# A change to a kernel

A Trainium2 kernel in Tile for eight cores. Each change is traced through the code before it is run; then its result is given, and at the end why.

## The inputs

From the reference program:

~~~python
kernel_name = 'mk_prb_d1_jaxref_r8_58dbd1'
~~~

The reference program's inputs, by name, type and shape, before any split over the cores:

~~~text
L0_attn_x: bfloat16 [16, 512, 128]
L0_attn_ln_g: bfloat16 [128]
L0_attn_ln_b: bfloat16 [128]
L0_attn_Wq: bfloat16 [128, 128]
L0_attn_bq: bfloat16 [128]
L0_attn_Wk: bfloat16 [128, 128]
L0_attn_bk: bfloat16 [128]
L0_attn_Wv: bfloat16 [128, 128]
L0_attn_bv: bfloat16 [128]
L0_ffn_router_w: bfloat16 [8, 128]
L0_ffn_expert_bias: bfloat16 [8]
L0_ffn_w1: bfloat16 [8, 256, 128]
L0_ffn_w3: bfloat16 [8, 256, 128]
L0_ffn_w2: bfloat16 [8, 128, 256]
L0_ffn_sw1: bfloat16 [2, 256, 128]
L0_ffn_sw3: bfloat16 [2, 256, 128]
L0_ffn_sw2: bfloat16 [2, 128, 256]
~~~

## The kernel

This version passes the check below. Parts that the changes do not touch are left out, as marked.

~~~python
import ml_dtypes
import numpy as np
from concourse import mybir
import concourse.bass as bass
F32 = mybir.dt.float32
BF = mybir.dt.bfloat16
I32 = mybir.dt.int32
U32 = mybir.dt.uint32
AF = mybir.ActivationFunctionType
ALU = mybir.AluOpType
AX = mybir.AxisListType
EPS = 1e-5
SHIFT = 60.0
SAFE_BOUND = 132.0
NT = 23
def input_shard_spec():
    return {"L0_attn_x": (("core_a", "core_b", "hbm"), None, None)}
def _consts():
    p = np.arange(128)
    ident = np.eye(128)
    blockones = (p[:, None] // 8 == np.arange(16)[None, :]).astype(np.float64)
    sel = np.zeros((128, 64))
    for j in range(4):
# ... lines 24 to 31 stand in the diff
    place = np.zeros((128, 4, 128))
    spare = np.zeros((128, 4))
    for i in h:
        place[i, i % 4, spare_row[i]] = 1.0
        spare[spare_row[i], i % 4] = 1.0
    bfc = np.concatenate([bfc, place.reshape(128, 512).astype(ml_dtypes.bfloat16)], axis=1)
    iota = np.tile(np.arange(8, dtype=np.float32)[None, :], (128, 1))
    e = np.arange(8)
# ... lines 40 to 46 stand in the diff
    nc = tc.nc
    out = outs[0]
    x = ins["L0_attn_x"]
# ... lines 50 to 79 stand in the diff
            nc.sync.dma_start(out=dst, in_=src, transpose=True)
        tload(w1s[:].rearrange("p t h -> p (t h)"), ins["L0_ffn_sw1"].rearrange("e h d -> (e h) d"))
        for i, n in enumerate(("L0_attn_Wq", "L0_attn_Wk", "L0_attn_Wv")):
# ... lines 83 to 96 stand in the diff
        vecs = sb.tile([128, 3], BF, name="vecs")
        for i, n in enumerate(("L0_attn_ln_g", "L0_attn_ln_b", "L0_attn_bq")):
            nc.gpsimd.dma_start(out=vecs[:, i : i + 1], in_=ins[n][:].rearrange("(p o) -> p o", o=1))
        bv = sb.tile([128, 128], BF, name="bv")
        nc.gpsimd.dma_start(
            out=bv[:], in_=ins["L0_attn_bv"][:].rearrange("(o p) -> o p", o=1).to_broadcast([128, 128])
        )
        rw_n = sb.tile([8, 128], BF, name="rw_n")
        nc.gpsimd.dma_start(out=rw_n[:], in_=ins["L0_ffn_router_w"][:, :])
        eb = sb.tile([128, 8], BF, name="eb")
        nc.gpsimd.dma_start(
            out=eb[:], in_=ins["L0_ffn_expert_bias"][:].rearrange("(o p) -> o p", o=1).to_broadcast([128, 8])
# ... lines 109 to 115 left out
        def clear_v(b, eng):
            eng.memset(vp[:, b].rearrange("p k h c -> p (k h c)").bitcast(F32), 0.0)
            eng.memset(vp[:, b, :, :, 8:9], 1.0)
# ... lines 119 to 121 left out
        bc = lambda ap, sh: ap.to_broadcast(sh)
        mv = sb.tile([128, 2, 4, 2], F32, name="mv")
        rs = sb.tile([128, 2, 2, 4], F32, name="rs")
        xn = sb.tile([128, 2, 4, 128], BF, name="xn")
# ... lines 126 to 136 left out
        def var_eps(b, kind):
            if kind:
                nc.vector.tensor_scalar(ve[:, b, 1], mv[:, b, :, 1], 1.0 + EPS, EPS * EPS, ALU.mult, ALU.add)
            else:
                nc.vector.tensor_scalar(ve[:, b, 0], mv[:, b, :, 1], EPS, None, ALU.add)
# ... lines 142 to 144 left out
        def norm_rows(b, kind, js=range(4)):
            dst = (xn, xb)[kind]
            for j in js:
                rstd = rs[:, b, kind, j : j + 1]
                if b == 0:
                    nc.vector.tensor_scalar(
                        dst[:, b, j], x_sb[:, b, j], mv[:, b, j, 0:1], rstd, ALU.subtract, ALU.mult
                    )
                else:
                    nc.gpsimd.tensor_scalar(
                        dst[:, b, j], x_sb[:, b, j], rstd, nmr[:, kind, j : j + 1], ALU.mult, ALU.add
                    )
        tps = {}
        def norm_t(b, kind, tag):
            tp = tps[b, kind] = bank(tag, BF, "tp")
            for j in range(4):
                nc.tensor.transpose(tp[:, j * 128 : j * 128 + 128], (xn, xb)[kind][:, b, j], ident)
        def norm_evac(b, kind):
            if kind == 0:
                if b == 0:
                    nc.scalar.activation(xnT[:, b], tps[b, 0][:], AF.Copy)
                else:
                    nc.vector.tensor_copy(xnT[:, b], tps[b, 0][:])
            else:
# ... lines 169 to 194 stand in the diff
            nc.vector.tensor_tensor(ggs[:, b, u], h3[:], ggs[:, b, u], ALU.mult)
        base = sb.tile([128, 2, 4, 128], F32, name="base")
        def shared_w2(b, tag, qts=range(4)):
            fp = bank(tag, name="fp")
            for qt in qts:
                for u in range(4):
                    nc.tensor.matmul(
                        fp[:, qt * 128 : qt * 128 + 128],
                        lhsT=ggs[:, b, u, qt * 128 : qt * 128 + 128],
                        rhs=w2s[:, u % 2, u // 2],
                        start=(u == 0),
                        stop=(u == 3),
# ... lines 207 to 236 stand in the diff
                    engines=[mybir.EngineType.SP],
                    min_val=0,
                    max_val=14,
# ... lines 240 to 250 stand in the diff
            w = 128 * len(tiles(g))
            for h in range(2):
                for i, k in enumerate(tiles(g)):
# ... lines 254 to 273 stand in the diff
            for i, k in enumerate(tiles(g)):
# ... lines 275 to 289 stand in the diff
                nc.gpsimd.indirect_dma_start(
                    out=yg[:, t, c],
                    out_offset=None,
                    in_=y_d[:, :],
                    in_offset=bass.IndirectOffsetOnAxis(ap=s_u[:, c, t : t + 1], axis=0),
                )
        def combine(t):
            for c in range(2):
                bt = base[:, t // 4, t % 4]
                nc.vector.scalar_tensor_tensor(bt, yg[:, t, c], wch[:, c, t : t + 1], bt, ALU.mult, ALU.add)
# ... lines 300 to 308 left out
        def q_part(b, tag):
            pq = bank(tag, name="pq")
            nc.tensor.matmul(pq[:], lhsT=wqkv[:, 0], rhs=xaT[:, b], start=True, stop=True)
            ps["q", b] = pq
        def q_evac(b):
            if b == 0:
                nc.scalar.activation(qT[:, b], ps["q", b][:], AF.Identity, bias=bqs[:], scale=8.0**-0.5)
            else:
                nc.vector.tensor_scalar(qT[:, b], ps["q", b][:], vecs[:, 2:3], 8.0**-0.5, ALU.add, ALU.mult)
        def q_copies(b):
            nc.sync.dma_start(out=qx[:, :, b], in_=qT[:, b].unsqueeze(1).to_broadcast([128, 3, 512]))
        def k_part(b, tag):
            pk = bank(tag, name="pk")
            nc.tensor.matmul(pk[:], lhsT=wqkv[:, 1], rhs=xaT[:, b], start=True, stop=True)
            ps["k", b] = pk
        def k_evac(b):
            nc.vector.tensor_scalar(
                kT[:, b], ps["k", b][:], 1.0, 0.0, ALU.mult, ALU.add, accum_out=nkb[:, b : b + 1]
            )
            nc.vector.tensor_scalar(nkb[:, b : b + 1], nkb[:, b : b + 1], -1.0 / 512, None, ALU.mult)
        def k_centre(b):
            eng = nc.vector
            eng.tensor_scalar(kc[:, b], kT[:, b], 1.0, nkb[:, b : b + 1], ALU.mult, ALU.add)
        def k_mask(b, gs):
            for g in gs:
                if b or g == 0:
                    nc.vector.tensor_scalar(
                        kg[:, g, b], kT[:, b], nkb[:, b : b + 1], kmask[:, g : g + 1], ALU.add, ALU.mult
                    )
                else:
                    nc.gpsimd.tensor_scalar(kg[:, g, b], kc[:, b], kmask[:, g : g + 1], 0.0, ALU.mult, ALU.add)
        def v_part(b, tag):
            pv = psB.tile([128, 4, 128], F32, name="pv", tag=tag)
            for kt in range(4):
                nc.tensor.matmul(
                    pv[:, kt], lhsT=xaT[:, b, kt * 128 : kt * 128 + 128], rhs=wqkv[:, 2], start=True, stop=True
                )
            ps["v", b] = pv
        def v_evac(b):
            nc.vector.tensor_tensor(
                vp[:, b, :, :, 0:8],
                ps["v", b][:].rearrange("p k (h d) -> p k h d", d=8),
                bc(bv[:].rearrange("p (h d) -> p h d", d=8).unsqueeze(1), [128, 4, 16, 8]),
                ALU.add,
            )
        rt = {}
        def router_a(tag):
            rp = bank(tag, BF, "rp")
            nc.tensor.transpose(rp[:, 0:8], rw_n[:], ident[0:8, 0:8])
            rt["rwT"] = sb.tile([128, 8], BF, name="rwT")
            nc.vector.tensor_copy(rt["rwT"][:], rp[:, 0:8])
        def router_mm(tag):
            rwT = rt["rwT"]
            lp = rt["lp"] = psB.tile([128, 9, 8], F32, name="lp", tag=tag)
# ... lines 363 to 366 left out
        def router_steps():
            lp = rt["lp"]
# ... lines 369 to 371 left out
            yield
# ... lines 373 to 375 left out
            nc.vector.tensor_tensor(t1[:], bc(mu, S), bc(ls[:, 8:9], S), ALU.mult)
            yield
            nc.vector.tensor_tensor(lg[:], ls[:, 0:8], t1[:], ALU.subtract)
            yield
            nc.vector.tensor_tensor(
                lg[:].rearrange("p (b j) e -> p b j e", b=2),
                lg[:].rearrange("p (b j) e -> p b j e", b=2),
                bc(rs[:, :, 0].unsqueeze(3), [128, 2, 4, 8]),
                ALU.mult,
            )
            yield
            nc.vector.tensor_tensor(lg[:], lg[:], bc(eb[:].unsqueeze(1), S), ALU.add)
            yield
            mx = sb.tile(S, F32, name="mx")
            ix = sb.tile(S, U32, name="ix")
            for t in range(8):
                nc.vector.max(mx[:, t], lg[:, t])
            yield
            df = rt["df"] = sb.tile([128, 8], F32, name="df")
# ... lines 395 to 397 left out
            yield
            oh = sb.tile([128, 2, 8, 8], F32, name="oh")
            iota = iota8.unsqueeze(1)
            nc.vector.tensor_tensor(oh[:, 0], bc(iota, S), bc(ix[:, :, 0:1], S), ALU.is_equal)
            nc.vector.tensor_tensor(oh[:, 1], bc(iota, S), bc(ix[:, :, 1:2], S), ALU.is_equal)
            m = sb.tile([128, 64], BF, name="m")
            flat = lambda ap: ap.rearrange("p t e -> p (t e)")
            nc.vector.tensor_tensor(m[:], flat(oh[:, 0]), flat(oh[:, 1]), ALU.add)
            yield
            rk = bank(rt["tag"], name="rk")
# ... lines 408 to 413 left out
            nc.tensor.matmul(rk[:, 0:64], lhsT=before, rhs=m[:], start=True, stop=False, skip_group_check=True)
# ... lines 415 to 420 left out
            nc.vector.tensor_scalar(nq[:], rk[:, 64:72], 1.0 / 128, None, ALU.mult)
            yield
            c88 = sb.tile(S, F32, name="c88")
            nc.vector.tensor_tensor(c88[:], bc(iota8.unsqueeze(1), S), bc(nq[:].unsqueeze(2), S), ALU.is_lt)
            te = sb.tile([128, 8], F32, name="te")
            nc.vector.tensor_reduce(te[:], c88[:], op=ALU.add, axis=AX.X)
            yield
            b88 = before8.rearrange("p (e f) -> p e f", e=8)
            nc.vector.tensor_tensor(c88[:], b88, bc(te[:].unsqueeze(1), S), ALU.mult)
            tb = sb.tile([128, 8], F32, name="tb")
            nc.vector.tensor_reduce(tb[:], c88[:], op=ALU.add, axis=AX.X)
            yield
            sl = sb.tile(S, F32, name="sl")
            rk3 = rk[:, 0:64].rearrange("p (t e) -> p t e", e=8)
            nc.vector.scalar_tensor_tensor(sl[:], bc(tb[:].unsqueeze(1), S), 128.0, rk3, ALU.mult, ALU.add)
            nc.vector.tensor_tensor(
                oh[:].rearrange("p c t e -> p c (t e)"),
                oh[:].rearrange("p c t e -> p c (t e)"),
                bc(flat(sl[:]).unsqueeze(1), [128, 2, 64]),
                ALU.mult,
            )
# ... lines 442 to 481 stand in the diff
            E8 = [1, 24, 8]
            nc.vector.tensor_tensor(ce[:], bc(ee[:].unsqueeze(1), E8), bc(iota24[0:1].unsqueeze(2), E8), ALU.is_le)
# ... lines 484 to 503 stand in the diff
            eng.tensor_tensor(sq[:, 0], qT[:, b], qT[:, b], ALU.mult)
            nc.vector.tensor_tensor(sq[:, 1], kc[:, b], kc[:, b], ALU.mult)
        def bound_mm(tag):
            np_ = bank(tag, name="np")[:, 0:128].rearrange("p (t i h) -> p t i h", t=4, i=2)
            for t in range(4):
                for i in range(2):
                    nc.tensor.matmul(
                        np_[:, t, i], lhsT=sq[:, i, t * 128 : t * 128 + 128], rhs=blk, start=True, stop=True
                    )
            bd["np"] = np_
        def bound_a():
            bd["nm"] = wk.tile([128, 32], F32, name="nm")
            nc.vector.tensor_reduce(bd["nm"][:], bd["np"].rearrange("p t i h -> p (i h) t"), op=ALU.max, axis=AX.X)
        def bound_b(tag):
            tp = bank(tag, name="nmT")[0:32, 0:128]
            nc.tensor.transpose(tp, bd["nm"][:], identf)
            bd["cm"] = wk.tile([32, 1], F32, name="cm32")
            nc.vector.tensor_reduce(bd["cm"][:], tp, op=ALU.max, axis=AX.X)
        def bound_c(tag, b):
            rp = bank(tag, name="rowp")[0:1, 0:32]
            nc.tensor.matmul(rp, lhsT=bd["cm"][:], rhs=identf[0:32, 0:32], start=True, stop=True)
            row = wk.tile([1, 32], F32, name="row")
            nc.vector.tensor_copy(row[:], rp)
            nc.vector.tensor_tensor(row[:, 0:16], row[:, 0:16], row[:, 16:32], ALU.mult)
            bm = wk.tile([1, 1], F32, name="bm")
            nc.vector.tensor_reduce(bm[:], row[:, 0:16], op=ALU.max, axis=AX.X)
# ... lines 530 to 533 left out
        def true_max(b):
            for h in range(16):
                j, g = h // 4, h % 4
                r = slice(32 * j, 32 * j + 32)
                for qt in range(4):
                    s2 = bank("m0", name="s2")
# ... lines 540 to 542 left out
                    nc.vector.tensor_reduce(cmx[:, qt, h : h + 1], s2[:], op=ALU.max, axis=AX.X)
            nc.vector.tensor_scalar(cmb[:], cmx[:], -1.0, SHIFT, ALU.mult, ALU.add)
            cp = bank("m0", BF, "cmp")[0:16, :].rearrange("h (q t) -> h q t", q=4)
            for qt in range(4):
                nc.tensor.transpose(cp[:, qt], cmb[:, qt], ident)
            nc.vector.tensor_copy(cmt[:], cp)
            for g in range(4):
                nc.vector.tensor_scalar(kg[:, g, b], kg[:, g, b], spare[:, g : g + 1], None, ALU.add)
                pl = bank("m0", name="pl")
                nc.tensor.matmul(
                    pl[:], lhsT=place[0:16, g], rhs=cmt[:].rearrange("h q t -> h (q t)"), start=True, stop=True
                )
                qd = qT[:, b] if g == 0 else qx[:, g - 1, b]
                nc.vector.scalar_tensor_tensor(qd, qd, kept[:, g : g + 1], pl[:], ALU.mult, ALU.add)
# ... lines 557 to 562 left out
        def scores_half(G, kp, split):
            qp, g = halves(G, kp)
            ss = [psS.tile([128, 2, 4, 2, 64], F32, name="s", tag="S") for _ in range(2)]
            for jps in ((1,), (0,)) if split else ((0, 1),):
# ... lines 567 to 579 left out
                for jp in jps:
                    p = ptiles[G, kp, jp] = pp.tile([128, 2, 4, 128], BF, name="p")
                    nc.scalar.activation(p[:], ss[jp][:].rearrange("k j t q p -> k j t (q p)"), AF.Exp, bias=-SHIFT)
        def redo_scores(G, kp):
            b, qh, g = groups[G]
            for j in range(4):
                r = slice(32 * j, 32 * j + 32)
                s1 = bank("m0", name="s1")
# ... lines 588 to 598 left out
        def scores(G, kp, split=False):
            b, qh, g = groups[G]
            if G >= 12:
                scores_half(G, kp, split)
                return
            ss = [psS.tile([128, 2, 2, 256], F32, name="s", tag="S") for _ in range(2)]
            for jps in ((1,), (0,)) if split else ((0, 1),):
                for k2 in range(2):
                    kt = 2 * kp + k2
                    for jp in jps:
                        for j in (2 * jp, 2 * jp + 1):
                            r = slice(32 * j, 32 * j + 32)
                            nc.tensor.matmul(
                                ss[j // 2][:, j % 2, k2],
                                lhsT=kg[r, g, b, kt * 128 : kt * 128 + 128],
                                rhs=QG(g, b, slice(qh * 256, qh * 256 + 256), r),
                                start=True,
                                stop=True,
                            )
                for jp in jps:
                    ptiles[G, kp, jp] = pp.tile([128, 2, 2, 256], BF, name="p")
                    nc.scalar.activation(ptiles[G, kp, jp][:], ss[jp][:], AF.Exp, bias=-SHIFT)
        def weighted(G, kp, jps=(0, 1)):
            b, qh, g = groups[G]
            if kp == 0 and 0 in jps:
                avt[G] = psB.tile([128, 512], F32, name="av", tag="m0")
            av = avt[G]
# ... lines 626 to 654 left out
        def av_evac(G, cols=slice(0, 256)):
            avss[G] = wk.tile([128, 256], BF, name="avs")
            nc.vector.tensor_copy(avss[G][:, cols], avt[G][:, cols])
        def finish_half(G, tag, kps=(0, 1)):
# ... lines 659 to 661 left out
            ypb = psB.tile([128, 512], F32, name="yp", tag=tag)
            yp = ypb[r, 0 : 128 * n].rearrange("p (k q c) -> p k q c", k=n, q=2)
            for i, kp in enumerate(kps):
                for q in range(2):
                    c = 128 * kp + 64 * q
                    nc.tensor.matmul(yp[:, i, q], lhsT=avss[G][:, c : c + 64], rhs=sel, start=True, stop=True)
            normalize(ypb, r, g, n)
        def normalize(ypb, r, g, n, between=None):
            yp = ypb[r, 0 : 128 * n].rearrange("p (k j c) -> p k j c", k=n, c=16)
            rc = wk.tile([128, 2, 8], F32, name="rch")
            nc.vector.reciprocal(rc[r, 0:n], yp[:, :, :, 8])
            if between:
                between()
            nc.vector.tensor_tensor(
                yall[r, 1, 2:4].rearrange("p q j g d -> p g (q j) d")[:, g : g + n],
                yp[:, :, :, 0:8],
                bc(rc[r, 0:n].unsqueeze(3), [r.stop - r.start, n, 8, 8]),
                ALU.mult,
# ... lines 680 to 692 left out
        def finish(G, tag="m1"):
            if G >= 12:
                finish_half(G, tag)
                return
            b, qh, g = groups[G]
            avs = avss.pop(G)
            ypb = psB.tile([128, 512], F32, name="yp", tag=tag)
            yp = ypb[:, 0:128].rearrange("p (q j c) -> p q j c", q=2, j=4)
            for q in range(2):
                nc.tensor.matmul(
                    yp[:, q].rearrange("p j c -> p (j c)"),
                    lhsT=avs[:, q * 128 : q * 128 + 128],
                    rhs=sel,
                    start=True,
                    stop=True,
                )
            rc = wk.tile([128, 2, 4], F32, name="rc")
            nc.vector.reciprocal(rc[:], yp[:, :, :, 8])
            qs = slice(2 * qh, 2 * qh + 2)
            nc.vector.tensor_tensor(
                yall[:, b, qs, :, g], yp[:, :, :, 0:8], bc(rc[:].unsqueeze(3), [128, 2, 4, 8]), ALU.mult
            )
        def last_add(qp, g0, g1):
            r = slice(64 * qp, 64 * qp + 64)
            merge = lambda ap: ap[r, 1, 2:4].rearrange("p q j g d -> p (q j) (g d)")[:, :, 8 * g0 : 8 * g1]
            nc.vector.tensor_tensor(
                merge(outt),
                merge(yall),
                base[r, 1, 2:4].rearrange("p q (j e) -> p (q j) e", j=4)[:, :, 8 * g0 : 8 * g1],
                ALU.add,
            )
        every = sb.tile([128, 4, 8, 256], BF, name="every")
        def send(c, r=slice(0, 128)):
            b, qh = c // 2, c % 2
            qs = slice(2 * qh, 2 * qh + 2)
            src = outt[r, b, qs].rearrange("p q j g d -> p (q j g d)")
            if c < 3:
                nc.vector.tensor_tensor(
                    src,
                    yall[:, b, qs].rearrange("p q j g d -> p (q j g d)"),
                    base[:, b, qs].rearrange("p q d -> p (q d)"),
                    ALU.add,
                )
            got = every[r, c]
            name = "s%d_%d" % (c, r.start)
            with tc.collective(replica_groups=[list(range(8))], shared_outs=[got], sems=1, stream=name) as cc:
                (recv,) = cc.sems
                inc = cc.remote_dma_broadcast_einops(got, src, remote_sem=recv, repeat="R p f -> S p R f")
                cc.wait_inc(recv, inc, acquire=[got])
            ov = out.rearrange("(r b) (p h f) d -> b h p r (f d)", b=2, p=128, h=2)[b, qh, r]
            half = ov.shape[0] // 2
            for h in (slice(0, half), slice(half, 2 * half)):
                nc.sync.dma_start(out=ov[h], in_=got[h])
        def send_last():
            rs_ = [slice(64, 88), slice(88, 128)]
            src = [outt[r, 1, 2:4].rearrange("p q j g d -> p (q j g d)") for r in rs_]
            got = [every[r, 3] for r in rs_]
# ... lines 750 to 760 left out
        A, B = "m0", "m1"
        with tc.manual_schedule(engines={E.PE, E.Activation, E.DVE, E.Pool, E.SP}):
            def keep_warm(n, pool, tag):
                wm = pool.tile([128, 512], F32, name="wm", tag=tag)
                for i in range(n):
                    nc.tensor.matmul(
                        wm[:].rearrange("p (a c) -> p a c", a=4),
                        lhsT=onesb[:],
                        rhs=onesb[:].unsqueeze(1).to_broadcast([128, 4, 128]),
                        start=True,
                        stop=True,
# ... lines 772 to 777 stand in the diff
                aggr(0, j - 1)
            aggr(0, 3)
            var_eps(0, 0)
            var_eps(0, 1)
            merged = lambda t, b: t[:, b].rearrange("p k j -> p (k j)")
            nc.scalar.activation(merged(rs, 0), merged(ve, 0), AF.Sqrt)
            nc.scalar.activation(warm[:, 1:2], warm[:, 0:1], AF.Silu)
# ... lines 785 to 787 left out
            norm_t(0, 1, A)
            norm_rows(0, 0)
            norm_t(0, 0, B)
            norm_evac(0, 1)
            norm_evac(0, 0)
            nc.vector.tensor_scalar(bqs[:], vecs[:, 2:3], 8.0**-0.5, None, ALU.mult)
            k_part(0, A)
            q_part(0, "S")
            q_evac(0)
            k_evac(0)
# ... lines 798 to 804 stand in the diff
            shared_h1(0, 1)
            squares(0)
            k_mask(0, (1,))
            stat(1, 1)
            stat(1, 2)
            aggr(1, 0)
            stat(1, 3)
# ... lines 812 to 817 left out
            scores(0, 0)
            router_a(B)
            bound_mm(A)
            bound_a()
            router_mm(B)
            bound_b(A)
            rt["tag"] = B
            R = router_steps()
            step = lambda: next(R)
            step()
            bound_c(A, 0)
            step()
            scores(0, 1)
            nc.vector.scalar_tensor_tensor(
                nmr[:], rs[:, 1], -1.0, bc(mv[:, 1, :, 0].unsqueeze(1), [128, 2, 4]), ALU.mult, ALU.mult
            )
# ... lines 834 to 840 stand in the diff
            v_part(0, A)
            step()
            step()
            scores(1, 0)
            step()
            v_evac(0)
            step()
            step()
            scores(1, 1)
            router_th()
            def redo_if_unsafe(b, spec):
                v = nc.values_load(flag[0:1, b : b + 1], min_val=0, max_val=1)
                with tc.If(v == 0):
                    true_max(b)
                    for G in spec:
                        for kp in range(2):
                            redo_scores(G, kp)
            redo_if_unsafe(0, (0, 1))
            def av(G):
# ... lines 860 to 971 stand in the diff
            yp2 = psB.tile([128, 512], F32, name="yp2", tag=B)
            weighted_direct(yp2, 0, 0)
            weighted_direct(yp2, 0, 1)
            finish_half(14, A)
            yp3 = psS.tile([128, 512], F32, name="yp3", tag="S")
            weighted_direct(yp3, 1, 0)
# ... lines 978 to 982 left out
~~~

## The check

Each version is built for the chip and then run in the instruction-level simulator with its race detector on. The run must end, and the outputs must be finite and agree with the reference within bounds. A version can fail by a data race, a semaphore race, a deadlock, NaN or inf, wrong values, a read of memory that it has not written, or a refusal by the build. The simulator fills memory that was never written with NaN and refuses most reads of bytes that still belong to an earlier tile. Tile gives a tile its slot at its first write; tiles of one tag take their slots in the order in which the code first writes them, while other ready work may be reordered; a deadlock over slots is found when the kernel is built. The race detector takes semaphore waits and drains, with what follows from them, as order. Queue order serves between TensorE's matmuls and transposes, except in the row-tile case below; on another engine it does not order a compute instruction's write after an earlier compute instruction's read, whatever the distance. It also counts as data races, when nothing orders them, two engines on one PSUM bank and 32-partition quadrant, reads included; two matmuls from different row tiles of one tiling mode into one bank and quadrant; and two Pool instructions in which different Q7 cores both read or both write the same 16 partitions, the cores being counted from each operand's start partition. A wait on an engine's compute instruction covers its earlier compute instructions. Most reads of SBUF or PSUM bytes last written under another tensor's name are refused, padding included.

## Change 1, to the kernel above

~~~diff
--- before.py
+++ after.py
@@ -24,8 +24,7 @@
         for c in range(9):
             sel[32 * j + c, 16 * j + c] = 1.0
     before = (p[:, None] < p[None, :]).astype(np.float64)
-    row = np.tile(p[None, :].astype(np.float64), (128, 1))
-    bfc = np.concatenate([ident, blockones, sel, before, row], axis=1).astype(ml_dtypes.bfloat16)
+    bfc = np.concatenate([ident, blockones, sel, before], axis=1).astype(ml_dtypes.bfloat16)
     mk = (p[:, None] % 32 // 8 == np.arange(4)[None, :]).astype(np.float32)
     h = np.arange(16)
     spare_row = 32 * (h // 4) + 8 * ((h % 4 + 1) % 4)
@@ -40,7 +39,7 @@
     before8 = np.tile((e[None, :] < e[:, None]).astype(np.float32).reshape(1, 64), (128, 1))
     iota24 = np.tile(np.arange(24, dtype=np.float32)[None, :], (128, 1))
     fc = np.concatenate(
-        [mk, iota, np.eye(128), spare, 1.0 - spare, before8, p[:, None], iota24], axis=1
+        [mk, iota, np.eye(128), spare, 1.0 - spare, before8, iota24], axis=1
     ).astype(np.float32)
     return bfc, fc
 def kernel(tc, ins, outs):
@@ -50,30 +49,31 @@
     bfc_np, fc_np = _consts()
     bfc_d = nc.inline_tensor(bfc_np, name="bf_consts")
     fc_d = nc.inline_tensor(fc_np, name="f_consts")
-    xn_d = nc.dram_tensor("xn_dram", [1024, 128], BF)
+    xs_d = nc.dram_tensor("xs_dram", [128 * NT, 128], BF)
     y_d = nc.dram_tensor("y_dram", [128 * NT, 128], F32)
     with tc.sbuf_pool(name="sb", bufs=1) as sb, tc.sbuf_pool(name="work", bufs=2) as wk, tc.sbuf_pool(
-        name="pp", bufs=15
-    ) as pp, tc.sbuf_pool(name="wp", bufs=4) as wpool, tc.sbuf_pool(name="gp", bufs=3) as gp, tc.psum_pool(name="psS", bufs=3) as psS, tc.psum_pool(name="psB", bufs=1) as psB:
+        name="pp", bufs=12
+    ) as pp, tc.psum_pool(name="psS", bufs=3) as psS, tc.psum_pool(name="psB", bufs=1) as psB:
         x_sb = sb.tile([128, 2, 4, 128], BF, name="x_sb")
         for b in range(2):
             nc.sync.dma_start(out=x_sb[:, b], in_=x[b].rearrange("(p j) d -> p j d", p=128))
-        bfc = sb.tile([128, 976], BF, name="bfc")
+        bfc = sb.tile([128, 848], BF, name="bfc")
         nc.scalar.dma_start(out=bfc[:, 0:208], in_=bfc_d[:, 0:208])
-        fc = sb.tile([128, 237], F32, name="fc")
+        fc = sb.tile([128, 236], F32, name="fc")
         ident, blk, sel = bfc[:, 0:128], bfc[:, 128:144], bfc[:, 144:208]
-        before, row128 = bfc[:, 208:336], bfc[:, 336:464]
-        before8, pcol, iota24 = fc[:, 148:212], fc[:, 212:213], fc[:, 213:237]
-        place = bfc[:, 464:976].rearrange("p (g m) -> p g m", g=4)
+        before = bfc[:, 208:336]
+        before8, iota24 = fc[:, 148:212], fc[:, 212:236]
+        place = bfc[:, 336:848].rearrange("p (g m) -> p g m", g=4)
         spare, kept = fc[:, 140:144], fc[:, 144:148]
         kmask, iota8, identf = fc[:, 0:4], fc[:, 4:12], fc[:, 12:140]
         w1s = sb.tile([128, 4, 128], BF, name="w1s")
         w3s = sb.tile([128, 4, 128], BF, name="w3s")
         w2s = sb.tile([128, 2, 2, 128], BF, name="w2s")
         wcat = sb.tile([128, 3, 16, 128], BF, name="wcat")
-        xg = sb.tile([128, 24, 128], BF, name="xg")
-        w2r = xg[:, 0:16].rearrange("p (a e) d -> p a e d", a=2)
-        wts = {}
+        gg = sb.tile([128, 6, 2, 512], BF, name="gg")
+        w2r = gg[:, 0:2].rearrange("p g a t -> p (g a t)").rearrange("p (a e d) -> p a e d", a=2, d=128)
+        wt = sb.tile([128, 6, 4, 3, 2, 128], BF, name="wt")
+        wts = [wt[:, g] for g in range(6)]
         xrT = sb.tile([128, 2, 512], BF, name="xrT")
         wqkv = sb.tile([128, 3, 128], BF, name="wqkv")
         def tload(dst, src):
@@ -83,14 +83,14 @@
             nc.sync.dma_start(out=wqkv[:, i], in_=ins[n][:, :])
         tload(xrT[:].rearrange("p b t -> p (b t)"), x.rearrange("b t d -> (b t) d"))
         nc.sync.dma_start(out=fc[:], in_=fc_d[:, :])
-        nc.sync.dma_start(out=bfc[:, 208:464], in_=bfc_d[:, 208:464])
+        nc.sync.dma_start(out=bfc[:, 208:336], in_=bfc_d[:, 208:336])
         def late_loads():
             tload(wcat[:, 0].rearrange("p t h -> p (t h)"), ins["L0_ffn_w1"].rearrange("e h d -> (e h) d"))
             tload(wcat[:, 1].rearrange("p t h -> p (t h)"), ins["L0_ffn_w3"].rearrange("e h d -> (e h) d"))
             tload(w2r.rearrange("p a e d -> p a (e d)"), ins["L0_ffn_w2"].rearrange("e d h -> (e d) h"))
             for a in range(2):
                 nc.sync.dma_start(out=wcat[:, 2].rearrange("p (e a) d -> p a e d", a=2)[:, a], in_=w2r[:, a])
-            nc.sync.dma_start(out=bfc[:, 464:976], in_=bfc_d[:, 464:976])
+            nc.sync.dma_start(out=bfc[:, 336:848], in_=bfc_d[:, 336:848])
         def small_loads():
             tload(w3s[:].rearrange("p t h -> p (t h)"), ins["L0_ffn_sw3"].rearrange("e h d -> (e h) d"))
             tload(w2s[:].rearrange("p a e d -> p a (e d)"), ins["L0_ffn_sw2"].rearrange("e d h -> (e d) h"))
@@ -169,26 +169,13 @@
                 nc.vector.tensor_scalar(xaT[:, b], tps[b, 1][:], vecs[:, 0:1], vecs[:, 1:2], ALU.mult, ALU.add)
         def bank(tag, dtype=F32, name="bk"):
             return (psS if tag == "S" else psB).tile([128, 512], dtype, name=name, tag=tag)
-        scr = sb.tile([128, 2048], BF, name="scr")
         ggs = sb.tile([128, 2, 4, 512], BF, name="ggs")
-        th = scr[:].bitcast(F32).rearrange("p (a t) -> p a t", a=2)
-        opened = []
-        def open_gate(dst, hp, w):
-            nc.scalar.activation(th[:, :, 0:w], hp[:, :, 0:w], AF.Tanh, scale=0.5)
-            opened.append((dst, hp, w))
-        def shut_gate():
-            for dst, hp, w in opened:
-                nc.vector.scalar_tensor_tensor(dst, th[:, :, 0:w], 1.0, hp[:, :, 0:w], ALU.add, ALU.mult)
-            opened.clear()
         def shared_h1(b, pair):
             hp = psS.tile([128, 2, 512], F32, name="hp", tag="S")
             u = 2 * pair
             for i in range(2):
                 nc.tensor.matmul(hp[:, i], lhsT=w1s[:, u + i], rhs=xnT[:, b], start=True, stop=True)
-            if b == 0:
-                nc.scalar.activation(ggs[:, b, u : u + 2], hp[:], AF.Silu)
-            else:
-                open_gate(ggs[:, b, u : u + 2], hp, 512)
+            nc.scalar.activation(ggs[:, b, u : u + 2], hp[:], AF.Silu)
         def shared_h3(b, u, tag):
             h3 = bank(tag, name="h3")
             nc.tensor.matmul(h3[:], lhsT=w3s[:, u], rhs=xnT[:, b], start=True, stop=True)
@@ -207,30 +194,34 @@
                     )
             bv_ = base[:, b].rearrange("p q d -> p (q d)")
             xv = x_sb[:, b].rearrange("p q d -> p (q d)")
-            if b == 0:
-                nc.vector.tensor_tensor(bv_, fp[:], xv, ALU.add)
-            else:
-                nc.vector.scalar_tensor_tensor(bv_, fp[:], 0.5, xv, ALU.mult, ALU.add)
-        idx = sb.tile([128, 24], U32, name="idx")
+            nc.vector.tensor_tensor(bv_, fp[:], xv, ALU.add)
         s_u = sb.tile([128, 2, 8], U32, name="s_u")
         wch = sb.tile([128, 2, 8], F32, name="wch")
         ek = sb.tile([1, 24], I32, name="ek")
-        xgT, ggr = {}, {}
-        gg1 = sb.tile([128, 2, 512], BF, name="gg1")
-        ysb = sb.tile([128, 512], F32, name="ysb")
+        xgT = sb.tile([128, 6, 4, 128], BF, name="xgT")
+        ysb = sb.tile([128, 2, 512], F32, name="ysb")
         yg = wcat[:, 0:2].rearrange("p m u d -> p (m u d)").bitcast(F32).rearrange("p (t c d) -> p t c d", t=8, c=2)
         def tiles(g):
             return range(4 * g, min(4 * g + 4, NT))
-        def dispatch(g):
-            for k in tiles(g):
-                nc.gpsimd.indirect_dma_start(
-                    out=xg[:, k],
-                    out_offset=None,
-                    in_=xn_d[:, :],
-                    in_offset=bass.IndirectOffsetOnAxis(ap=idx[:, k : k + 1], axis=0),
+        def blank():
+            zero = sb.tile([128, 128], BF, name="zero")
+            nc.gpsimd.memset(zero[:].bitcast(F32), 0.0)
+            nc.sync.dma_start(
+                out=xs_d[:, :].rearrange("(a p) d -> p a d", p=128), in_=zero[:].unsqueeze(1).to_broadcast([128, NT, 128])
+            )
+        sent = []
+        def dispatch(t):
+            for c in range(2):
+                i = nc.gpsimd.indirect_dma_start(
+                    out=xs_d[:, :],
+                    out_offset=bass.IndirectOffsetOnAxis(ap=s_u[:, c, t : t + 1], axis=0),
+                    in_=xn[:, t // 4, t % 4],
+                    in_offset=None,
                 )
+                for o in sent:
+                    tc.declare_no_dep(i.ins, o.ins, reason="every (token, choice) has a slot of its own")
+                sent.append(i)
         def fetch(g):
-            wts[g] = wpool.tile([128, 4, 3, 2, 128], BF, name="wt")
             for i, k in enumerate(tiles(g)):
                 v = nc.values_load(
                     ek[0:1, k : k + 1],
@@ -240,11 +231,12 @@
                     skip_runtime_bounds_check_because="clamped to 7 and doubled when computed",
                 )
                 nc.sync.dma_start(out=wts[g][:, i], in_=wcat[:, :, bass.ds(v, 2)])
-        def turn(g):
-            n = len(tiles(g))
-            xgT[g] = gp.tile([128, 4, 128], BF, name="xgT")
+        def turn(g0, g1):
+            a0, a1 = 4 * g0, min(4 * g1, NT)
             nc.sync.dma_start(
-                out=xgT[g][:, 0:n], in_=xg[:, 4 * g : 4 * g + n].rearrange("p a d -> p (a d)"), transpose=True
+                out=xgT[:, g0:g1].rearrange("p g a s -> p (g a s)")[:, 0 : 128 * (a1 - a0)],
+                in_=xs_d[128 * a0 : 128 * a1, :],
+                transpose=True,
             )
         def routed_h1(g):
             hp = psS.tile([128, 2, 512], F32, name="hp", tag="S")
@@ -254,20 +246,19 @@
                     nc.tensor.matmul(
                         hp[:, h, 128 * i : 128 * i + 128],
                         lhsT=wts[g][:, i, 0, h],
-                        rhs=xgT[g][:, i],
+                        rhs=xgT[:, g, i],
                         start=True,
                         stop=True,
                     )
-            ggr[g] = gg1
-            open_gate(ggr[g][:, :, 0:w], hp, w)
+            nc.scalar.activation(gg[:, g, :, 0:w], hp[:, :, 0:w], AF.Silu)
         def routed_h3(g, h, tag):
             h3 = bank(tag, name="h3")
             w = 128 * len(tiles(g))
             for i, k in enumerate(tiles(g)):
                 nc.tensor.matmul(
-                    h3[:, 128 * i : 128 * i + 128], lhsT=wts[g][:, i, 1, h], rhs=xgT[g][:, i], start=True, stop=True
+                    h3[:, 128 * i : 128 * i + 128], lhsT=wts[g][:, i, 1, h], rhs=xgT[:, g, i], start=True, stop=True
                 )
-            nc.vector.tensor_tensor(ggr[g][:, h, 0:w], h3[:, 0:w], ggr[g][:, h, 0:w], ALU.mult)
+            nc.vector.tensor_tensor(gg[:, g, h, 0:w], h3[:, 0:w], gg[:, g, h, 0:w], ALU.mult)
         def routed_w2(g, tag):
             yp = bank(tag, name="y")
             n = len(tiles(g))
@@ -275,15 +266,16 @@
                 for h in range(2):
                     nc.tensor.matmul(
                         yp[:, 128 * i : 128 * i + 128],
-                        lhsT=ggr[g][:, h, 128 * i : 128 * i + 128],
+                        lhsT=gg[:, g, h, 128 * i : 128 * i + 128],
                         rhs=wts[g][:, i, 2, h],
                         start=(h == 0),
                         stop=(h == 1),
                     )
-            nc.vector.tensor_copy(ysb[:, 0 : 128 * n], yp[:, 0 : 128 * n])
+            ys = ysb[:, g % 2]
+            nc.vector.tensor_copy(ys[:, 0 : 128 * n], yp[:, 0 : 128 * n])
             nc.sync.dma_start(
                 out=y_d[512 * g : 512 * g + 128 * n, :].rearrange("(a p) d -> p a d", p=128),
-                in_=ysb[:, 0 : 128 * n].rearrange("p (a d) -> p a d", d=128),
+                in_=ys[:, 0 : 128 * n].rearrange("p (a d) -> p a d", d=128),
             )
         def collect(t):
             for c in range(2):
@@ -442,40 +434,8 @@
             sf = sb.tile([128, 16], F32, name="sf")
             nc.vector.tensor_reduce(sf[:], oh[:].rearrange("p c t e -> p (c t) e"), op=ALU.add, axis=AX.X)
             yield
-            su = s_u[:].rearrange("p c t -> p (c t)")
-            nc.vector.tensor_copy(su, sf[:])
-            au = sb.tile([128, 16], U32, name="au")
-            nc.vector.tensor_scalar(au[:], su, 7, None, ALU.logical_shift_right)
-            af = sb.tile([128, 16], F32, name="af")
-            nc.vector.tensor_copy(af[:], au[:])
-            bf = sb.tile([128, 16], F32, name="bf")
-            nc.vector.scalar_tensor_tensor(bf[:], af[:], -128.0, sf[:], ALU.mult, ALU.add)
-            yield
-            oa = sb.tile([128, 2, 8, 24], BF, name="oa")
-            A = [128, 16, 24]
-            oa3 = oa[:].rearrange("p c t a -> p (c t) a")
-            nc.vector.tensor_tensor(oa3, bc(iota24.unsqueeze(1), A), bc(af[:].unsqueeze(2), A), ALU.is_equal)
-            pa = sb.tile([128, 16, 2, 24], BF, name="pa")
-            nc.vector.tensor_scalar(pa[:, :, 0], oa3, pcol, None, ALU.mult)
-            for c in range(2):
-                nc.vector.tensor_tensor(
-                    pa[:, 8 * c : 8 * c + 8, 1], oa[:, c], bc(iota8.unsqueeze(2), [128, 8, 24]), ALU.mult
-                )
-            yield
-            ob = scr[:].rearrange("p (i b) -> p i b", b=128)
-            for i in range(16):
-                eng = nc.vector if i < 11 else nc.gpsimd
-                eng.tensor_scalar(ob[:, i], row128, bf[:, i : i + 1], None, ALU.is_equal)
-            yield
-            ik = bank(rt["tag"], name="ik")
-            for i in range(16):
-                nc.tensor.matmul(
-                    ik[:, 0:48],
-                    lhsT=ob[:, i],
-                    rhs=pa[:, i].rearrange("p h a -> p (h a)"),
-                    start=(i == 0),
-                    stop=(i == 15),
-                )
+            nc.vector.tensor_copy(s_u[:].rearrange("p c t -> p (c t)"), sf[:])
+            yield
             ee = sb.tile([1, 8], F32, name="ee")
             nc.vector.tensor_tensor(ee[:], tb[0:1], te[0:1], ALU.add)
             ce = sb.tile([1, 24, 8], F32, name="ce")
@@ -484,20 +444,17 @@
             ef = sb.tile([1, 24], F32, name="ef")
             nc.vector.tensor_reduce(ef[:], ce[:], op=ALU.add, axis=AX.X)
             nc.vector.tensor_scalar(ek[:], ef[:], 7.0, 2.0, ALU.min, ALU.mult)
-            ih = sb.tile([128, 24], F32, name="ih")
-            nc.vector.tensor_scalar(ih[:], ik[:, 24:48], 128.0, None, ALU.mult)
-            nc.vector.tensor_tensor(idx[:], ih[:], ik[:, 0:24], ALU.add)
             yield
         def router_th():
             th = rt["th"] = sb.tile([128, 8], F32, name="th")
             nc.scalar.activation(th[:], rt["df"][:], AF.Tanh, scale=0.5)
         def router_weights():
             th = rt["th"]
-            nc.vector.tensor_scalar(wch[:, 0], th[:], 0.25, 0.25, ALU.mult, ALU.add)
-            nc.vector.tensor_scalar(wch[:, 1], th[:], -0.25, 0.25, ALU.mult, ALU.add)
+            nc.vector.tensor_scalar(wch[:, 0], th[:], 0.5, 0.5, ALU.mult, ALU.add)
+            nc.vector.tensor_scalar(wch[:, 1], th[:], -0.5, 0.5, ALU.mult, ALU.add)
         yall = sb.tile([128, 2, 4, 4, 4, 8], F32, name="yall")
         flag = sb.tile([1, 2], I32, name="flag")
-        sq = scr[:, 0:1024].rearrange("p (i t) -> p i t", i=2)
+        sq = gg[:, 5]
         bd = {}
         def squares(b):
             eng = nc.vector if b else nc.gpsimd
@@ -772,6 +729,7 @@
                     )
             keep_warm(10, psS, "S")
             clear_v(1, nc.gpsimd)
+            blank()
             stat(0, 0)
             for j in range(1, 4):
                 stat(0, j)
@@ -798,7 +756,6 @@
             q_copies(0)
             k_mask(0, (0,))
             small_loads()
-            nc.sync.dma_start(out=xn_d[0:512, :].rearrange("(j p) d -> p j d", p=128), in_=xn[:, 0])
             late_loads()
             k_centre(0)
             shared_h1(0, 0)
@@ -834,7 +791,6 @@
             step()
             step()
             norm_rows(1, 0)
-            nc.sync.dma_start(out=xn_d[512:1024, :].rearrange("(j p) d -> p j d", p=128), in_=xn[:, 1])
             k_mask(0, (2, 3))
             norm_rows(1, 1)
             step()
@@ -860,112 +816,131 @@
                 weighted(G, 0)
                 weighted(G, 1)
                 av_evac(G)
-            h1_at = {5: 0, 6: 1, 7: 2, 8: 3, 9: 4, 10: 5}
-            h3_at = {G + 1: g for G, g in h1_at.items()}
-            w2_at = {G + 2: g for G, g in h1_at.items()}
-            late = False
-            for G in range(2, 16):
+            for G in range(2, 8):
                 scores(G, 0)
                 if G == 2:
                     step()
                     step()
                     step()
+                    for t in range(8):
+                        dispatch(t)
+                    step()
+                    router_weights()
                     av(0)
-                    step()
-                    step()
+                    for g in range(5):
+                        fetch(g)
+                    for g in (0, 2, 4):
+                        turn(g, g + 2)
+                    fetch(5)
                 else:
                     if G == 3:
-                        step()
                         finish(1, A)
-                        dispatch(0)
-                        fetch(0)
-                        dispatch(1)
                     av(G - 1)
-                if G == 3:
-                    norm_t(1, 1, B)
-                    norm_evac(1, 1)
-                    router_weights()
-                if G == 4:
-                    q_part(1, B)
-                    q_evac(1)
-                    q_copies(1)
-                    for gg in range(2, 6):
-                        dispatch(gg)
-                    turn(0)
-                    fetch(1)
-                    turn(1)
-                    fetch(2)
-                    turn(2)
-                if G == 5:
-                    bound_b(B)
-                    fetch(3)
-                if G == 6:
-                    norm_t(1, 0, B)
-                    norm_evac(1, 0)
-                if G == 7:
-                    turn(3)
-                if G in w2_at:
-                    routed_w2(w2_at[G], B)
-                if G == 14:
-                    shared_w2(0, B)
-                if G == 15:
-                    shared_w2(1, B)
-                shut_gate()
-                if G == 12:
-                    for t in range(8):
-                        collect(t)
-                scores(G, 1, split=late)
-                late = False
-                if G == 2:
-                    av(1)
-                    finish(0, A)
-                elif G < 15:
-                    finish(G - 1, A)
                 if G == 3:
                     k_part(1, B)
                     k_evac(1)
                 if G == 4:
+                    norm_t(1, 0, B)
+                    norm_evac(1, 0)
+                    k_mask(1, (0, 1))
+                if G == 5:
+                    bound_b(B)
+                    shared_h3(0, 1, B)
+                if G == 6:
+                    shared_h3(0, 2, B)
+                if G == 7:
+                    v_part(1, B)
+                    v_evac(1)
+                scores(G, 1)
+                if G == 7:
+                    redo_if_unsafe(1, ())
+                if G == 2:
+                    av(1)
+                    finish(0, A)
+                    norm_t(1, 1, B)
+                    norm_evac(1, 1)
+                else:
+                    finish(G - 1, A)
+                if G == 3:
+                    q_part(1, B)
+                    q_evac(1)
+                    q_copies(1)
                     k_centre(1)
                     squares(1)
+                if G == 4:
                     bound_mm(B)
                     bound_a()
+                    shared_h3(0, 0, B)
+                    k_mask(1, (2, 3))
                 if G == 5:
-                    k_mask(1, (0, 1))
                     bound_c(B, 1)
                 if G == 6:
-                    v_part(1, A)
-                    v_evac(1)
-                    k_mask(1, (2, 3))
+                    shared_h3(0, 3, B)
                 if G == 7:
-                    redo_if_unsafe(1, ())
-                if G in h3_at:
-                    routed_h3(h3_at[G], 0, B)
-                    routed_h3(h3_at[G], 1, B)
-                if G in (7, 8):
-                    fetch(G - 3)
-                    turn(G - 3)
-                if G in h1_at:
-                    routed_h1(h1_at[G])
-                    late = True
-                if G in (11, 12):
-                    shared_h1(1, G - 11)
-                    late = True
-                for b, u in {3: (), 4: (), 12: ((0, 0), (0, 1), (1, 0)), 13: ((0, 2), (0, 3), (1, 1)),
-                             14: ((1, 2), (1, 3))}.get(G, ()):
-                    shared_h3(b, u, B)
-                if G == 14:
-                    combine(0)
-                    combine(1)
-                    send(0)
+                    shared_w2(0, B)
+            routed_h1(0)
+            routed_h1(1)
+            routed_h1(2)
+            av(7)
+            finish(7, A)
+            routed_h3(0, 0, B)
+            routed_h3(0, 1, A)
+            routed_h1(3)
+            routed_h3(1, 0, B)
+            routed_h3(1, 1, A)
+            shared_h1(1, 0)
+            routed_h1(4)
+            routed_w2(0, B)
+            routed_h3(2, 0, A)
+            shared_h1(1, 1)
+            routed_h1(5)
+            routed_h3(2, 1, B)
+            routed_w2(1, A)
+            routed_h3(3, 0, B)
+            routed_h3(3, 1, A)
+            scores(8, 0)
+            routed_w2(2, B)
+            routed_h3(4, 0, A)
+            routed_h3(4, 1, B)
+            scores(8, 1)
+            routed_w2(3, A)
+            routed_h3(5, 0, B)
+            routed_h3(5, 1, A)
+            scores(9, 0)
+            routed_w2(4, B)
+            av(8)
+            routed_w2(5, B)
+            for t in range(8):
+                collect(t)
+            for G in range(9, 16):
+                if G > 9:
+                    scores(G, 0)
+                    av(G - 1)
+                    if G == 12:
+                        shared_w2(1, B)
+                    if G in (10, 11):
+                        shared_h3(1, 2 * (G - 10), B)
+                    if G == 13:
+                        combine(0)
+                        combine(1)
+                        send(0)
+                    if G == 14:
+                        combine(4)
+                        combine(5)
+                        send(2)
+                scores(G, 1)
+                if G < 15:
+                    finish(G - 1, A)
+                if G in (10, 11):
+                    shared_h3(1, 2 * (G - 10) + 1, B)
+                if G == 13:
                     combine(2)
                     combine(3)
                     send(1)
-                if G == 15:
-                    combine(4)
-                    combine(5)
-                    send(2)
+                if G == 14:
                     combine(6)
                     combine(7)
+                if G == 15:
                     last_add(0, 0, 4)
                     send(3, slice(0, 64))
             last = slice(64, 128)
~~~

### Trace

1. The diff, in order.
 - Constants: `row` leaves `bfc` (976 to 848 columns); `p[:, None]` leaves `fc` (237 to 236).
 - DRAM: `xn_d` becomes `xs_d` [2944, 128].
 - Pools: `pp` goes from 15 to 12 slots; `wp` and `gp` go. Tiles `gg`, `wt`, `xgT` and a two-half `ysb` arrive; `xg`, `scr`, `gg1` and `idx` go.
 - Gates: tanh halves become `AF.Silu`; the 0.5 in `shared_w2` and the 0.25 in `router_weights` change.
 - Routing: `dispatch` scatters from `xn` into `xs_d`; `blank` zeroes it; `turn` transposes from DRAM, two groups at a time.
 - Router: the index build goes; `sq` moves to `gg[:, 5]`.
 - Main sequence: rewritten, with new uses of m0, m1 and S.

2. Constants. `fc` is 4+8+128+4+4+64+24 = 236, so `before8` is 148:212 and `iota24` 212:236. `bfc` is 128+16+64+128+512 = 848, so `place` is 336:848. Loads cover 0:208, 208:336 and 336:848, every column once.

3. Aliases. `gg[:, 0:2]` has 2·2·512 = 2048 elements and `w2r` 2·8·128 = 2048. `sq = gg[:, 5]` is [128, 2, 512], as the two `sq` writes need. `w2r` is read by the two `wcat` copies long before `routed_h1(0)` writes `gg[:, 0]`; `bound_mm` reads `sq` at G=4, before `routed_h1(5)`. All are views of one tile, so the name is the same and Tile orders the overwrites.

4. Space. `wt` is 36864 B against 24576 for `wp`; `gg` adds 12288, `xgT` 6144 against 3072, `ysb` 2048 more, `zero` 256. Against that, `xg` frees 6144, `pp` 3·2048 = 6144, `scr` 4096, `gg1` 2048, and the router temporaries over 2 KiB. Net growth is about 9 KiB. Several tiles are in omitted lines, so the total cannot be formed exactly; the visible large tiles leave room below the 208 KiB the Trainium skill's SBUF page gives as usable.

5. Router step count. Printed yields before the changed part: 12, through `sf`. New ones: after the `s_u` copy (13) and after `ek` (14). Calls to `step()`: 2 around `bound_c`, 3 near `norm_rows`, 2 after `v_part`, 1, then 2, making 10; at G=2 three more, then one. That is 14. The old count was 10+6 = 16 against 12+4 = 16 yields, so the omitted lines hide no extra one. `dispatch` comes after step 13, when `s_u` is written; `fetch` after step 14, when `ek` is written. Neither reads early.

6. Values. silu(x) is 0.5·x·(1+tanh(x/2)). The old gate produced twice that, and 0.25 and 0.5 compensated. The new gate is the whole silu; weights are 0.5±0.5·th and `base` takes no 0.5 for b=1. The scaling agrees. `ggs` for b=0 was already Silu.

7. Scatter indices. Tokens: `x_sb` is `(p j) d`, tile t = 4b+j, source `xn[:, t // 4, t % 4]`, indices `s_u[:, c, t]`. The gather in `collect` uses the same `s_u[:, c, t]`, so slot order is self-consistent. 2048 choices fill at most 16+7 = 23 tiles, rows below 2944. Unused rows are zero through `blank`: its output covers 23 blocks of 128 partitions. No row read by `turn` is unwritten.

8. Scatter order. Do the 16 scatters race? `declare_no_dep` removes the edges between them; each (token, choice) has a different slot, so their bytes differ, and the Trainium skill's DMA page requires uniqueness only within one scatter, which holds. Against `blank`, the no-dep names only earlier scatters, so the edge from the zeroing write stays. Does `turn` wait for all 16? The DMA page says same-queue DMAs are not ordered, so it needs a wait that covers all 16. Its read overlaps `xs_d[:, :]` of every scatter, and nothing removes those edges; whether the tracker keeps every undeclared earlier writer is not shown. This remains the main risk, not a finding.

9. `turn`. g0=0: rows 0:1024 into 8 tiles of `xgT`. g0=2: 1024:2048. g0=4: a0=16, a1=23, rows 2048:2944 into 896 columns. Rows are multiples of 16, bf16, issued from SP, into SBUF. The other printed transposes are also on SP, so one stream. `routed_h1(5)` reads only i=0..2, w=384; block 23 of `xgT` is not read, nor is tail `gg[:, 5, :, 384:]` in h3 or w2.

10. `wt`. `fetch(0..4)` and `fetch(5)` write separate slices; no slot is reused. `yg` overlays `wcat[:, 0:2]`, first written in `collect`, after every fetch, with the tracked write-after-read.

11. `pp` slots. Scores 0 and 1 take 8, `scores(2, 0)` makes 10, `av(0)` frees 4, `scores(2, 1)` makes 8, `av(1)` leaves 4. From there 6 at each `av` up to `av(6)`, and 4 at `av(7)`. After `av(7)` zero; scores 8 and `(9, 0)` make 6 before `av(8)`. The maximum is 10 of 12.

12. m1. G=2: `norm_t(1,1)`, evacuated. G=3: `k_part`, then `q_part`. G=4: `norm_t(1,0)`, `np`, `h3`. G=5: `nmT`, `h3`, `rowp`. G=6: two `h3`. G=7: `v_part`, then `shared_w2`. Each tile's reader is issued before the next writer, so the single slot turns over. m0 alternates `av`, `finish`, and after G=7 `routed_h3`/`routed_w2`, with `finish(7, A)` before `routed_h3(0, 1, A)`. At G=7 `av(6)` is evacuated before the If takes m0, and `finish(6, A)` follows it. S: `routed_h1(0..2)` need three slots, freed by exps then silus in the Activation order.

13. Operand readiness for b=1. `xaT[1]` precedes `k_part`, `q_part` and `v_part`; `nkb` precedes `k_centre` and `k_mask`; all four `kg` masks are done at G=4, the flag at G=5, the If at G=7, `scores(8, 0)` later. `xnT[1]` at G=4 precedes `shared_h1(1, ...)`. `h3(1, 0..3)` finish at G=11, `shared_w2(1, B)` at G=12.

14. Tail. `send(0)` at G=13 needs groups 0-3 and t 0,1; `send(2)` at G=14 needs groups 8-11, finished at G=12, and `combine(4)`, `combine(5)`, just before. `combine(6)`, `combine(7)` precede `last_add`. `ysb` halves alternate, with tracked waits on the store two groups before.

15. Cross-queue cycle? SP waits in `turn` for Pool's scatters; these wait on `s_u` (DVE) and on `blank`, issued earlier on SP. No edge returns.

16. Weighing. Shapes, counts, slots and scaling close. The riskiest new access is the `turn` read of `xs_d` behind 16 mutually undeclared scatters; the line that closes it is the exemption covering only `for o in sent`, leaving scatter-to-turn edges. A pass is expected; a data race there is the next likely result.

Verdict before the run: it passes the check (chance of passing: 70 in 100).

### Result

The version passed the check.

## Why change 1 passed

A near version read memory that it had not written, or went out of bounds:

~~~text
concourse.bass_interp.WorkerFailure: Worker process crashed during simulation: 1 (exit code 1), 2 (exit code 1), 3 (exit code 1), 4 (exit code 1), 5 (exit code 1), 6 (exit code 1), 7 (exit code 1), 8 (exit code 1)
Worker 1 raised RuntimeError: Attempt to read data for sbuf tensor qx_169 (id: 44) accessed memory that's uninitialized
(The other workers' errors are in this exception's `raised`, and on stderr.)
~~~

From that version to this one:

~~~diff
--- before.py
+++ after.py
@@ -865,4 +865,5 @@
                     q_part(1, B)
                     q_evac(1)
+                    q_copies(1)
                     k_centre(1)
                     squares(1)
~~~

One place to break was the rewritten G loop, where several batch-1 steps, `q_copies(1)` among them, were moved to another trip. `qx` is the case the near version shows. `q_copies` is the printed writer that copies `qT` into it: `nc.sync.dma_start(out=qx[:, :, b], in_=qT[:, b].unsqueeze(1).to_broadcast([128, 3, 512]))`. For b=1 this version makes that call at G=3, after `q_evac(1)` has written `qT[:, 1]`.

The near version differs only by lacking `q_copies(1)`. Its message, a read of `qx_169` as "uninitialized", fits the half `qx[:, :, 1]` having no writer but `true_max`, which reads it before writing it. The message names no reader. Likely it is a batch-1 score matmul with g above 0, since `true_max` uses `qx[:, g - 1, b]` for those g; the body of `QG` is not printed.

Tile orders accesses that exist; it cannot supply a missing write. The deciding rule is the check's own: most reads of memory never written are refused, a score matmul's included.

The scatter is the other risk. `declare_no_dep` names only pairs of scatters, not `blank` or `turn`, and the run passed.

The trace in hindsight. The forecast was right. Step 13 came nearest to the deciding line: it lists `xaT`, `nkb`, `kg`, the flag and `xnT` for b=1, but leaves out `qx` and `q_copies(1)`, the very write the near version lacks. Step 9 rightly closed the ranges that the transposes read; step 8 left the edges from the scatters to `turn` open as the main risk, and step 16 took them as kept.

The m1 order in step 12, from G=2 to G=7, agrees with the printed calls.

Step 8's doubt, whether every undeclared scatter is kept as a writer before `turn`, is not settled by the pass, which shows only that the simulator reported no race there; on a chip, not run. Step 4 rested on left-out lines; the build accepted the space.

To carry over. When a schedule is rewritten by moving helper calls between loop trips, list every buffer the later matmuls read per batch and find the call that writes each half, copies such as `q_copies(1)` included.
